# A change to a kernel

A Trainium2 kernel in raw Bass. Each change is traced through the code before it is run; then its result is given, and at the end why.

## The inputs

The reference program's inputs, by name, type and shape:

~~~text
L0_attn_x: float32 [16, 512, 256]
L0_attn_ln0_w: float32 [256]
L0_attn_ln0_b: float32 [256]
L0_attn_ln1_w: float32 [4, 256]
L0_attn_ln1_b: float32 [4, 256]
L0_attn_ln2_w: float32 [4, 256]
L0_attn_ln2_b: float32 [4, 256]
L0_attn_time_decay: float32 [4, 256]
L0_attn_time_first: float32 [4, 256]
L0_attn_tmk: float32 [4, 256]
L0_attn_tmv: float32 [4, 256]
L0_attn_tmr: float32 [4, 256]
L0_attn_Wk: float32 [4, 256, 256]
L0_attn_Wv: float32 [4, 256, 256]
L0_attn_Wr: float32 [4, 256, 256]
L0_attn_Wo: float32 [4, 256, 256]
L0_attn_cmk: float32 [4, 256]
L0_attn_cmr: float32 [4, 256]
L0_attn_Wck: float32 [4, 1024, 256]
L0_attn_Wcv: float32 [4, 256, 1024]
L0_attn_Wcr: float32 [4, 256, 256]
L0_ffn_Wc: float32 [256, 32, 4]
L0_ffn_bc: float32 [32, 4]
L0_ffn_W1: float32 [32, 4, 256, 32]
L0_ffn_b1: float32 [32, 4, 32]
L0_ffn_W2: float32 [32, 4, 256, 32]
L0_ffn_b2: float32 [32, 4, 256]
~~~

## The kernel

This version passes the check below. Parts that the changes do not touch are left out, as marked.

~~~python
import concourse.bass as bass
from concourse import mybir
from contextlib import ExitStack
F32 = mybir.dt.float32
F32R = mybir.dt.float32r
ALU = mybir.AluOpType
ACT = mybir.ActivationFunctionType
AX = mybir.AxisListType
P = 128
SEQS, T, C, F = 16, 512, 256, 1024
LAYERS = 4
CB, FB, TT = C // P, F // P, T // P
STEPS = LAYERS * SEQS
EPS = 1e-5
NEG = -1e38
(LN1W, LN1B, LN2W, LN2B, DECAY, FIRST, TMK, TMV, TMR, CMK, CMR) = range(11)
NPAR = 11
SLOTS = 5
PASSES = ((0, 0), (0, 1), (1, 0))
G = 32
E_, S_, EF = 32, 4, 32
ES = E_ * S_
CHUNKS = 2
CH = SEQS // CHUNKS
NG = CH * T // G
GT = P // G
OCT = 8
def later(count):
    return not isinstance(count, int) or count > 0
def held(dve, spare, sem, count):
    dve.wait_ge(sem, count)
    dve.memset(spare, 0.0)
def rwkv_moe(nc, x_in, ln0, par_in, kvr_in, wo_in, wck_in, wcr_in, wcv_in, ident_in,
             wc_in, bctie_in, w1_in, b1_in, w2_in, b2_in, out):
    outer = ExitStack()
    with outer:
        ident = outer.enter_context(nc.sbuf_tensor("ident", [P, P], F32))
        eps_pow = outer.enter_context(nc.sbuf_tensor("eps_pow", [P, TT], F32))
        x_mem = nc.dram_tensor("x_mem", (SEQS, T, C), F32, kind="Internal").ap()
        layers(nc, ident, eps_pow, x_mem, x_in, ln0, ident_in, par_in, kvr_in, wo_in, wck_in, wcr_in, wcv_in)
        experts(nc, ident, eps_pow, x_mem, x_in, wc_in, bctie_in, w1_in, b1_in, w2_in, b2_in, out)
def layers(nc, ident, eps_pow, x_mem, x_in, ln0, ident_in, par_in, kvr_in, wo_in, wck_in, wcr_in, wcv_in):
    ctx = ExitStack()
    with ctx:
        def sb(name, shape):
            return ctx.enter_context(nc.sbuf_tensor(name, shape, F32))
        def halves(name, shape):
            return [ctx.enter_context(nc.sbuf_tensor(name + end, shape, F32R)) for end in ("_hi", "_lo")]
        def sem(name):
            return ctx.enter_context(nc.semaphore(name))
        U = [P, CB, T]
# ... lines 52 to 84 left out
        pairs = [ctx.enter_context(nc.psum_tensor(f"pair{a}", [P, 2, 512], F32)) for a in range(4)]
# ... lines 86 to 119 left out
        def inside(n):
            return not isinstance(n, int) or 0 <= n < STEPS
        def pipeline(engine, step):
            step(0, True)
# ... lines 124 to 139 left out
            for i in range(STEPS - 2, STEPS + 2):
                step(i, False)
        def relieved(i, first):
            return first or isinstance(i, int) and i == SEQS - 2
        def slot(n):
            return x[:, bass.ds(n % SLOTS, 1), :, :].rearrange("p s t c -> p (s t) c")
        def col(which, n, cb):
            return par[:, which, bass.ds(n // SEQS, 1), cb]
        @block.sync
        def _(sp):
            def rows(mem, n):
                return mem[bass.ds(n % SEQS, 1)].rearrange("s (t p) c -> p (s t) c", p=P)
            def load(n, mem):
                if later(n):
                    sp.wait_ge(x_loaded, 16 * n)
                sp.dma_start(slot(n), rows(mem, n)).then_inc(x_loaded, 16)
            def weights(mem, l):
                return mem[bass.ds(l, 1)].rearrange("l p n -> (l p) n")
            def step(i, first, wide=None, kvr=None):
                if kvr is not None:
                    sp.wait_ge(kf_hi, 4 * SEQS * kvr - 8)
                    sp.wait_ge(kf_lo, 4 * SEQS * kvr - 8)
                    stage_kvr(kvr)
                if wide is not None and later(wide):
                    sp.wait_ge(kf_hi, 4 * SEQS * wide)
                    sp.wait_ge(kf_lo, 4 * SEQS * wide)
                if wide is not None:
                    if not later(wide):
                        sp.wait_ge(kvr_lo, 1)
                    sp.dma_start(whole[:].rearrange("p a b -> p (a b)"), weights(wck_in, wide)).then_inc(w_staged, 16)
                if inside(i + 2):
                    if inside(i - 3):
                        sp.wait_ge(x_stored, 16 * i - 32)
                    load(i + 2, x_in if first else x_mem)
                if wide is not None:
                    sp.wait_ge(w_hi, 2 * wide + 1)
                    sp.wait_ge(w_lo, 2 * wide + 1)
# ... lines 177 to 182 left out
            def stage_kvr(l):
                sp.dma_start(kvr_whole, weights(kvr_in, l)).then_inc(kvr_staged, 16)
            def out_weights(l):
                if later(l):
                    sp.wait_ge(wo_done, SEQS * l)
                sp.dma_start(wo_w[:].rearrange("p b c -> p (b c)"), weights(wo_in, l)).then_inc(wo_loaded, 16)
            def gate_weights(l):
                if later(l):
                    sp.wait_ge(cr_done, SEQS * l)
                sp.dma_start(wcr_w[:].rearrange("p b c -> p (b c)"), weights(wcr_in, l)).then_inc(cr_loaded, 16)
# ... lines 193 to 226 left out
        def _(pe):
            def kvr_of(k):
                return [half[:, k] for half in kvr_w]
            def channel_major_split(pair, w, inp, blocks, done):
                for j, m in enumerate(blocks):
                    for cb in range(CB):
                        for a, b in PASSES:
                            last = pe.matmul(pair[:, j, :], w[a][:, cb, m * P:(m + 1) * P], inp[b][:, cb, :],
                                             start=cb == 0 and a + b == 0, stop=cb == CB - 1 and (a, b) == PASSES[-1])
                last.then_inc(done, 1)
            def token_major_split(pair, inp, w, nb, tiles, done=None):
                for t in tiles:
                    for k in range(nb):
                        for a, b in PASSES:
                            last = pe.matmul(pair[:, t // 2, (t % 2) * C:(t % 2 + 1) * C], inp[a][:, k, t * P:(t + 1) * P],
                                             w[b][:, k, :], start=k == 0 and a + b == 0, stop=k == nb - 1 and (a, b) == PASSES[-1])
                if done is not None:
                    last.then_inc(done, 1)
            def token_major(pair, inp, w, nb, done):
                for t in range(TT):
                    for b in range(nb):
                        last = pe.matmul(pair[:, t // 2, (t % 2) * C:(t % 2 + 1) * C], inp[:, b, t * P:(t + 1) * P],
                                         w[:, b, :], start=b == 0, stop=b == nb - 1)
                last.then_inc(done, 1)
            def transposes(pair, a, n):
                pe.wait_ge(xn[a], n + 1)
                xt = xd[a][:].rearrange("p a b -> p (a b)").rearrange("p (t c) -> p t c", t=TT)
                for cb in range(CB):
                    for t in range(TT):
                        last = pe.transpose(pair[:, cb, t * P:(t + 1) * P], xt[:, t, cb * P:(cb + 1) * P], ident[:])
                last.then_inc(tr[a], 1)
            def step(i, first, wide=None, kvr=None):
                now, prev, old, nxt = inside(i), inside(i - 1), inside(i - 2), inside(i + 1)
                if now:
# ... lines 261 to 285 left out
                    pe.wait_ge(k_copied, i + 1)
                    pe.wait_ge(x_lo[2], i + 1)
                    channel_major_split(pairs[0], kvr_of(2), kvr_x[2], range(CB), r_done)
                if nxt:
                    if now:
                        pe.wait_ge(v_copied, i + 1)
                    transposes(pairs[1], 0, i + 1)
                if prev:
                    pe.wait_ge(cr_loaded, 16 * ((i - 1) // SEQS) + 16)
                    pe.wait_ge(mixed2, 2 * i)
                    pe.wait_ge(hs[1], i)
                    token_major(pairs[2], xr2, wcr_w, CB, cr_done)
                    pe.wait_ge(w_lo, 2 * ((i - 1) // SEQS) + 1)
                    pe.wait_ge(xk2_hi, i)
                    pe.wait_ge(xk2_lo, i)
                    if old:
                        pe.wait_ge(gated2, i - 1)
                    channel_major_split(pairs[3], wck_w, xk2h, (0, 1), ck_done)
                    if now:
                        pe.wait_ge(th_ready, i + 1)
                    channel_major_split(pairs[0], wck_w, xk2h, (2, 3), ck_done)
                    if nxt:
                        pe.wait_ge(hs[0], i + 2)
                    channel_major_split(pairs[1], wck_w, xk2h, (4, 5), ck_done)
                    pe.wait_ge(th2_ready, i)
                    channel_major_split(pairs[2], wck_w, xk2h, (6, 7), ck_done)
                if now:
                    pe.wait_ge(wo_loaded, 16 * (i // SEQS) + 16)
                    if prev:
                        pe.wait_ge(relu_done, 4 * (i - 1) + 1)
                    pe.wait_ge(rw_ready, i + 1)
                    token_major(pairs[3], rw, wo_w, CB, wo_done)
            pe.wait_ge(const_loaded, 32)
            transposes(pairs[1], 0, 0)
            pipeline(pe, step)
        @block.scalar
        def _(act):
            def affine(pair, a, n, ready):
                act.wait_ge(tr[a], n + 1)
                if later(n):
                    if a:
                        act.wait_ge(mixed2, 2 * n)
                    else:
                        act.wait_ge(mixed1, 3 * n)
                wi, bi = (LN2W, LN2B) if a else (LN1W, LN1B)
                for cb in range(CB):
                    last = act.activation(h[a][:, cb, 1:], pair[:, cb, :], ACT.Identity,
                                          bias=col(bi, n, cb), scale=col(wi, n, cb))
                last.then_inc(ready, 1)
            def relu(m, j, wide, kvr):
                act.wait_ge(ck_done, 4 * m + j + 1)
                if j >= 2 or later(m):
                    act.wait_ge(kf_lo, 4 * m + j - 1)
                if wide is not None and not j:
                    act.wait_ge(w_lo, 2 * wide + 2)
                if kvr is not None and not j:
                    act.wait_ge(kvr_lo, kvr + 1)
                act.activation(whole[:, j % 2, :], pairs[(j + 3) % 4][:].rearrange("p a b -> p (a b)"),
                               ACT.Relu).then_inc(relu_done, 1)
            def kf_high(m, j):
                act.wait_ge(squared, 4 * m + j + 1)
                if not j and later(m):
                    act.wait_ge(cv_done, m)
                act.activation(kf[0][:, 2 * j:2 * j + 2, :].rearrange("p a b -> p (a b)"), whole[:, j % 2, :],
                               ACT.Identity).then_inc(kf_hi, 1)
            def kvr_high(l):
                act.wait_ge(kvr_staged, 16 * l + 16)
                if later(l):
                    act.wait_ge(r_done, SEQS * l)
                act.activation(kvr_w[0][:].rearrange("p a b c -> p (a b c)"), kvr_whole, ACT.Identity).then_inc(kvr_hi, 1)
            def x_high(a, n):
                act.wait_ge(mixed1, 3 * n + a + 1)
                if later(n):
                    act.wait_ge((k_done, v_done, r_done)[a], n)
                act.activation(kvr_x[a][0][:], xkvr[a][:], ACT.Identity).then_inc(x_hi[a], 1)
            def weights_high(w, k, l, used):
                act.wait_ge(w_staged, 32 * l + 16 * k + 16)
                if later(l):
                    act.wait_ge(used, (SEQS if k else 4 * SEQS) * l)
                act.activation(w[0][:].rearrange("p a b -> p (a b)"), whole[:].rearrange("p a b -> p (a b)"),
                               ACT.Identity).then_inc(w_hi, 1)
            def step(i, first, wide=None, kvr=None):
                now, prev, nxt = inside(i), inside(i - 1), inside(i + 1)
                if now:
                    act.wait_ge(k_done, i + 1)
                    if prev:
                        act.wait_ge(rw_ready, i)
                    act.activation(k_sb[:], pairs[0][:], ACT.Identity).then_inc(k_copied, 1)
                    act.wait_ge(v_done, i + 1)
                    act.activation(v_sb[:], pairs[1][:], ACT.Identity).then_inc(v_copied, 1)
                if prev:
                    affine(pairs[2], 1, i - 1, hs[1])
                if now:
                    act.wait_ge(e1_arg, i + 1)
                    for cb in range(CB):
                        last = act.activation(e1b[:, cb, :], e1b[:, cb, :], ACT.Exp, bias=col(DECAY, i, cb))
                    last.then_inc(e1b_ready, 1)
                    act.wait_ge(e2_arg, i + 1)
                    act.activation(e2b[:], e2b[:], ACT.Exp).then_inc(e2b_ready, 1)
                    act.wait_ge(e12_arg, 2 * i + 2)
                    act.activation(e12[:], e12[:], ACT.Exp).then_inc(e12_ready, 1)
                if wide is not None:
                    weights_high(wck_w, 0, wide, ck_done)
                if prev:
                    act.wait_ge(mixed2, 2 * i - 1)
                    if later(i - 1):
                        act.wait_ge(ck_done, 4 * i - 4)
                    act.activation(xk2h[0][:], xk2[:], ACT.Identity).then_inc(xk2_hi, 1)
                if now:
                    act.wait_ge(r_done, i + 1)
                    act.activation(th[:], pairs[0][:], ACT.Tanh, scale=0.5).then_inc(th_ready, 1)
                if wide is not None:
                    weights_high(wcv_w, 1, wide, cv_done)
                if kvr is not None:
                    kvr_high(kvr)
                if nxt:
                    affine(pairs[1], 0, i + 1, hs[0])
                if now:
                    act.wait_ge(den_ready, i + 1)
                    den = e12[:, 0]
                    act.activation(den, den, ACT.Ln).then_inc(ln_ready, 1)
                    act.wait_ge(ln_ready, i + 1)
                    act.activation(den, den, ACT.Exp, scale=-1.0).then_inc(rden_ready, 1)
                if nxt:
                    x_high(0, i + 1)
                if prev:
                    relu(i - 1, 0, wide, kvr)
                    act.wait_ge(cr_done, i)
                    if inside(i - 2):
                        act.wait_ge(x_done, i - 1)
                    act.activation(th2[:],
                                   pairs[2][:].rearrange("p a b -> p (a b)"), ACT.Tanh, scale=0.5).then_inc(th2_ready, 1)
                if prev:
                    relu(i - 1, 1, wide, kvr)
                    kf_high(i - 1, 0)
                    kf_high(i - 1, 1)
                if nxt:
                    x_high(1, i + 1)
                if prev:
                    relu(i - 1, 2, wide, kvr)
                    relu(i - 1, 3, wide, kvr)
                    kf_high(i - 1, 2)
                    kf_high(i - 1, 3)
                if nxt:
                    x_high(2, i + 1)
            act.wait_ge(par_loaded, 16)
            act.activation(par[:, DECAY], par[:, DECAY], ACT.Exp).then_inc(par_exp, 1)
            act.wait_ge(par_ready, 1)
            act.wait_ge(edges, 5)
            kvr_high(0)
            affine(pairs[1], 0, 0, hs[0])
            for a in range(3):
                x_high(a, 0)
            pipeline(act, step)
        @block.gpsimd
        def _(pool):
            def power(a, n):
                pool.wait_ge(var[a], n + 1)
                pool.tensor_tensor(rstd[a][:], ve[a][:], eps_pow[:], ALU.pow).then_inc(rs[a], 1)
            def x_low(a, n):
                pool.wait_ge(x_hi[a], n + 1)
                pool.tensor_tensor(kvr_x[a][1][:], xkvr[a][:], kvr_x[a][0][:], ALU.subtract).then_inc(x_lo[a], 1)
            def diff(a, n):
                pool.wait_ge(hs[a], n + 1)
                pool.tensor_tensor(xd[a][:], h[a][:, :, 1:], h[a][:, :, 0:T], ALU.subtract).then_inc(ds_[a], 1)
            def kf_low(m, j):
                pool.wait_ge(kf_hi, 4 * m + j + 1)
                pool.tensor_tensor(kf[1][:, 2 * j:2 * j + 2, :].rearrange("p a b -> p (a b)"), whole[:, j % 2, :],
                                   kf[0][:, 2 * j:2 * j + 2, :].rearrange("p a b -> p (a b)"),
                                   ALU.subtract).then_inc(kf_lo, 1)
            def step(i, first, wide=None, kvr=None):
                if inside(i - 1):
                    power(1, i - 1)
                if inside(i) and first:
                    x_low(2, i)
                if inside(i):
                    pool.wait_ge(pp_ready, i + 1)
                    pool.wait_ge(x_lo[1], i + 1)
                    pool.tensor_tensor(e1b[:], pp[:, :, 0:T], pp[:, :, 1:], ALU.subtract).then_inc(e1_arg, 1)
                    pool.tensor_tensor(e2b[:], k_sb[:], pp[:, :, 1:], ALU.subtract).then_inc(e2_arg, 1)
                if inside(i + 1):
                    power(0, i + 1)
                if inside(i - 1):
                    diff(1, i - 1)
                if inside(i):
                    pool.wait_ge(e2b_ready, i + 1)
                    pool.wait_ge(v_copied, i + 1)
                    pool.wait_ge(e12_arg, 2 * i + 2)
                    pool.tensor_tensor(nd[:], e2b[:], v_sb[:], ALU.mult).then_inc(ev_ready, 1)
                    pool.wait_ge(e12_ready, i + 1)
                    pool.tensor_tensor(v_sb[:], v_sb[:], e12[:, 1], ALU.mult).then_inc(m2_ready, 1)
                if inside(i - 1):
                    pool.wait_ge(xk2_hi, i)
                    pool.tensor_tensor(xk2h[1][:], xk2[:], xk2h[0][:], ALU.subtract).then_inc(xk2_lo, 1)
                if inside(i + 1):
                    diff(0, i + 1)
                if first:
                    power(2, i + 2)
                if inside(i + 1):
                    x_low(0, i + 1)
                if first:
                    power(3, i + 2)
                if inside(i - 1):
                    kf_low(i - 1, 0)
                    kf_low(i - 1, 1)
                if inside(i + 1):
                    x_low(1, i + 1)
                if inside(i - 1):
                    kf_low(i - 1, 2)
                    if first:
                        pool.wait_ge(relu_done, 4 * i)
                        pool.tensor_tensor(whole[:, 1, :], whole[:, 1, :], whole[:, 1, :], ALU.mult).then_inc(squared, 1)
                    kf_low(i - 1, 3)
            pool.memset(eps_pow[:], -0.5).then_inc(const_set, 1)
            pool.wait_ge(const_set, 1)
            for n in range(2):
                power(2, n)
                power(3, n)
            power(0, 0)
            diff(0, 0)
            x_low(0, 0)
            x_low(1, 0)
            pipeline(pool, step)
        @block.vector
        def _(dve):
            def norm_stats(a, n):
                for t in range(TT):
                    last = dve.bn_stats(st[a][:, t, :], slot(n)[:, t, :])
                last.then_inc(stats[a], 1)
                held(dve, spare[:], stats[a], n + 1)
                for t in range(TT):
                    last = dve.bn_aggr(mv[a][:, t, :], st[a][:, t, :])
                last.then_inc(aggr[a], 1)
                dve.wait_ge(aggr[a], n + 1)
                dve.tensor_scalar(ve[a][:], mv[a][:, :, 1], EPS, None, ALU.add).then_inc(var[a], 1)
            def normalise(a, n, dst):
                dve.wait_ge(rs[a], n + 1)
                for t in range(TT):
                    last = dve.tensor_scalar(dst[:, t, :], slot(n)[:, t, :], mv[a][:, t, 0:1], rstd[a][:, t:t + 1],
                                             ALU.subtract, ALU.mult)
                last.then_inc(xn[a], 1)
            def rows(a):
                return xd[a][:].rearrange("p a b -> p (a b)").rearrange("p (t c) -> p t c", t=TT)
            def first_stats(n):
                held(dve, spare[:], x_loaded, 16 * n + 16)
                norm_stats(2, n)
            def first_norm(n):
                normalise(2, n, slot(n))
                held(dve, spare[:], xn[2], n + 1)
                norm_stats(3, n)
            def second_norm(n):
                normalise(3, n, slot(n))
                dve.wait_ge(xn[3], n + 1)
                dve.tensor_tensor(slot(n), slot(n), ln0_sb[:, 0:1, :].to_broadcast([P, TT, C]), ALU.mult).then_inc(scaled, 1)
                dve.wait_ge(scaled, n + 1)
                dve.tensor_tensor(slot(n), slot(n), ln0_sb[:, 1:2, :].to_broadcast([P, TT, C]), ALU.add).then_inc(x_first, 1)
            def mix(dst, a, which, n, ready):
                for cb in range(CB):
                    last = dve.scalar_tensor_tensor(dst[:, cb, :], xd[a][:, cb, :], col(which, n, cb), h[a][:, cb, 0:T],
                                                    ALU.mult, ALU.add)
                last.then_inc(ready, 1)
            def mix_k(n):
                dve.wait_ge(ds_[0], n + 1)
                mix(xkvr[0], 0, TMK, n, mixed1)
            def mix_vr(n):
                mix(xkvr[1], 0, TMV, n, mixed1)
                mix(xkvr[2], 0, TMR, n, mixed1)
            def kvr_low(l):
                dve.wait_ge(kvr_hi, l + 1)
                dve.tensor_tensor(kvr_w[1][:].rearrange("p a b c -> p (a b c)"), kvr_whole,
                                  kvr_w[0][:].rearrange("p a b c -> p (a b c)"), ALU.subtract).then_inc(kvr_lo, 1)
            def weights_low(w, k, l):
                dve.wait_ge(w_hi, 2 * l + k + 1)
                dve.tensor_tensor(w[1][:].rearrange("p a b -> p (a b)"), whole[:].rearrange("p a b -> p (a b)"),
                                  w[0][:].rearrange("p a b -> p (a b)"), ALU.subtract).then_inc(w_lo, 1)
            def square(m, j):
                dve.wait_ge(relu_done, 4 * m + j + 1)
                dve.tensor_tensor(whole[:, j % 2, :], whole[:, j % 2, :], whole[:, j % 2, :], ALU.mult).then_inc(squared, 1)
            def step(i, first, wide=None, kvr=None):
                now, prev, old, nxt = inside(i), inside(i - 1), inside(i - 2), inside(i + 1)
                if prev:
                    xs = slot(i - 1)
                    dve.wait_ge(wo_done, i)
                    pair = pairs[3][:].rearrange("p a (b c) -> p (a b) c", c=C)
                    dve.scalar_tensor_tensor(xs, pair, 0.5, xs, ALU.mult, ALU.add).then_inc(x_mid, 1)
                if old and not relieved(i, first):
                    square(i - 2, 3)
                if prev:
                    held(dve, spare[:], x_mid, i)
                    norm_stats(1, i - 1)
                if now:
                    dve.wait_ge(k_copied, i + 1)
                    for cb in range(CB):
                        last = dve.tensor_tensor_scan(pp[:, cb, 1:], col(DECAY, i, cb).to_broadcast([P, T]), k_sb[:, cb, :],
                                                      NEG, ALU.add, ALU.max)
                    last.then_inc(pp_ready, 1)
                if prev:
                    if inside(i - 2):
                        dve.wait_ge(cr_done, i - 1)
                    normalise(1, i - 1, rows(1))
                if now:
                    dve.wait_ge(pp_ready, i + 1)
                    dve.wait_ge(x_lo[0], i + 1)
                    for cb in range(CB):
                        last = dve.scalar_tensor_tensor(nd[:, cb, :], k_sb[:, cb, :], col(FIRST, i, cb), pp[:, cb, 0:T],
                                                        ALU.add, ALU.subtract)
                    last.then_inc(nd_ready, 1)
                if nxt:
                    if not first:
                        held(dve, spare[:], x_loaded, 16 * (i + 1) + 16)
                    else:
                        held(dve, spare[:], x_first, i + 2)
                    norm_stats(0, i + 1)
                if now:
                    dve.wait_ge(nd_ready, i + 1)
                    dve.tensor_scalar(e12[:, 0], nd[:], -1.0, 0.0, ALU.mult, ALU.min).then_inc(e12_arg, 1)
                    dve.tensor_scalar(e12[:, 1], nd[:], 0.0, None, ALU.min).then_inc(e12_arg, 1)
                if now and not first:
                    dve.wait_ge(x_hi[2], i + 1)
                    dve.tensor_tensor(kvr_x[2][1][:], xkvr[2][:], kvr_x[2][0][:], ALU.subtract).then_inc(x_lo[2], 1)
                if nxt:
                    if now:
                        dve.wait_ge(x_lo[2], i + 1)
                    normalise(0, i + 1, rows(0))
                if wide is not None:
                    weights_low(wck_w, 0, wide)
                if prev:
                    dve.wait_ge(ds_[1], i)
                    mix(xk2, 1, CMK, i - 1, mixed2)
                    mix(xr2, 1, CMR, i - 1, mixed2)
                if now:
                    dve.wait_ge(e1b_ready, i + 1)
                    dve.wait_ge(e2b_ready, i + 1)
                    for cb in range(CB):
                        last = dve.tensor_tensor_scan(bb[:, cb, 1:], e1b[:, cb, :], e2b[:, cb, :], 0.0, ALU.mult, ALU.add)
                    last.then_inc(states, 1)
                    dve.wait_ge(ev_ready, i + 1)
                    for cb in range(CB):
                        last = dve.tensor_tensor_scan(aa[:, cb, 1:], e1b[:, cb, :], nd[:, cb, :], 0.0, ALU.mult, ALU.add)
                    last.then_inc(states, 1)
                if old:
                    dve.wait_ge(cv_done, i - 1)
                    dve.wait_ge(th2_ready, i - 1)
                    t2 = th2[:].rearrange("p (t c) -> p t c", t=TT)
                    pair = pairs[3][:].rearrange("p a (b c) -> p (a b) c", c=C)
                    dve.scalar_tensor_tensor(t2, t2, 1.0, pair, ALU.add, ALU.mult).then_inc(gated2, 1)
                if now:
                    dve.wait_ge(e12_ready, i + 1)
                    dve.wait_ge(states, 2 * i + 2)
                    dve.tensor_tensor(aa[:, :, 0:T], aa[:, :, 0:T], e12[:, 0], ALU.mult).then_inc(m1_ready, 1)
                    dve.tensor_tensor(e12[:, 0], bb[:, :, 0:T], e12[:, 0], ALU.mult).then_inc(m3_ready, 1)
                    dve.wait_ge(m1_ready, i + 1)
                    dve.wait_ge(m2_ready, i + 1)
                    dve.tensor_tensor(num[:], aa[:, :, 0:T], v_sb[:], ALU.add).then_inc(num_ready, 1)
                    dve.wait_ge(m3_ready, i + 1)
                    dve.tensor_tensor(e12[:, 0], e12[:, 0], e12[:, 1], ALU.add).then_inc(den_ready, 1)
                if wide is not None:
                    weights_low(wcv_w, 1, wide)
                if kvr is not None:
                    kvr_low(kvr)
                if first:
                    first_stats(i + 2)
                if nxt:
                    mix_k(i + 1)
                if old:
                    xs = slot(i - 2)
                    dve.wait_ge(gated2, i - 1)
                    dve.scalar_tensor_tensor(xs, t2, 0.5, xs, ALU.mult, ALU.add).then_inc(x_done, 1)
                if now:
                    dve.wait_ge(th_ready, i + 1)
                    dve.wait_ge(num_ready, i + 1)
                    dve.scalar_tensor_tensor(num[:], th[:], 1.0, num[:], ALU.add, ALU.mult).then_inc(gated, 1)
                if first:
                    first_norm(i + 2)
                if prev:
                    square(i - 1, 0)
                if now:
                    dve.wait_ge(rden_ready, i + 1)
                    dve.wait_ge(gated, i + 1)
                    if prev:
                        dve.wait_ge(xk2_lo, i)
                    dve.tensor_tensor(rw[:], num[:], e12[:, 0], ALU.mult).then_inc(rw_ready, 1)
                if prev:
                    square(i - 1, 1)
                if nxt:
                    mix_vr(i + 1)
                if prev:
                    square(i - 1, 2)
                if first:
                    second_norm(i + 2)
            for a in range(2):
                dve.memset(h[a][:, :, 0:1], 0.0).then_inc(edges, 1)
            dve.memset(pp[:, :, 0:1], NEG).then_inc(edges, 1)
            dve.memset(aa[:, :, 0:1], 0.0).then_inc(edges, 1)
            dve.memset(bb[:, :, 0:1], 0.0).then_inc(edges, 1)
            dve.wait_ge(par_exp, 1)
            dve.tensor_scalar(par[:, DECAY], par[:, DECAY], -1.0, None, ALU.mult).then_inc(par_ready, 1)
            dve.wait_ge(const_loaded, 32)
            for n in range(2):
                first_stats(n)
                first_norm(n)
                second_norm(n)
            held(dve, spare[:], x_first, 1)
            norm_stats(0, 0)
            normalise(0, 0, rows(0))
            kvr_low(0)
            mix_k(0)
            mix_vr(0)
            pipeline(dve, step)
def experts(nc, ident, eps_pow, x_mem, x_in, wc_in, bctie_in, w1_in, b1_in, w2_in, b2_in, out):
    ROWS = E_ * NG // (TT * C)
    SPREAD = 2 * TT * C // (S_ * NG)
    ctx = ExitStack()
    with ctx:
        def sb(name, shape):
            return ctx.enter_context(nc.sbuf_tensor(name, shape, F32))
        def sem(name):
            return ctx.enter_context(nc.semaphore(name))
        spare = sb("spare_e", [P, 1])
        wc = sb("wc", [P, CB, ES])
        bct = sb("bct", [P, 1 + G])
        b1 = sb("b1", [P, E_])
        b2 = sb("b2", [P, C])
        st, mv = sb("st_e", [P, TT, 6]), sb("mv_e", [P, TT, 2])
        ve, rstd = sb("ve_e", [P, TT]), sb("rstd_e", [P, TT])
        xa = sb("xa", [P, ROWS, TT, C])
        gmax = sb("gmax", [P, T // G])
        perm = sb("perm", [P, CH, T])
        work = sb("work", [P, 2 * TT * C])
        xnT = work[:, 0:CB * T].rearrange("p (cb t) -> p cb t", cb=CB)
        pT = work[:, CB * T:CB * T + 2 * TT * ES].rearrange("p (b t es) -> p b t es", b=2, t=TT)
        spread = work[:].rearrange("p (b s n) -> p b s n", b=SPREAD, s=S_)
        res = work[:].rearrange("p (b g c) -> p b g c", b=2, g=GT)
        big = sb("big", [P, CB * ES * NG])
        perm_x = big[:].rearrange("p (cb es n) -> p cb es n", cb=CB, es=ES)
        res_t = big[:].rearrange("p (n cb es) -> p n cb es", cb=CB, es=ES)
        inner = sb("inner", [P, E_, NG])
        xi = inner[:].rearrange("p e n -> p (e n)").rearrange("p (b t c) -> p b t c", b=ROWS, t=TT)
        ring = sb("ring", [P, 2, OCT * C])
        w1 = ring[:].rearrange("p b (cb es f) -> p b cb es f", cb=CB, es=OCT * S_)
        w2 = ring[:].rearrange("p b (e c) -> p b e c", e=OCT)
        banks = [ctx.enter_context(nc.psum_tensor(f"bank{a}", [P, 512], F32)) for a in range(8)]
        x1_mem = nc.dram_tensor("x1_mem", (SEQS, T, C), F32, kind="Internal").ap()
        NOCT = E_ // OCT
        loaded, chunk_free = sem("loaded"), sem("chunk_free")
        xo_loaded, x1_done, x1_stored = sem("xo_loaded"), sem("x1_done"), sem("x1_stored")
        stats, aggr, var, rs, xn = sem("stats_e"), sem("aggr_e"), sem("var_e"), sem("rs_e"), sem("xn_e")
        trd, xT, lgd, lgs, gm, perm_ok = sem("trd"), sem("xT"), sem("lgd"), sem("lgs"), sem("gm"), sem("perm_ok")
        pTd, pTc = sem("pTd"), sem("pTc")
        gat = sem("gat")
        gat_act, gat_dve = sem("gat_act"), sem("gat_dve")
        w_loaded, w1d, inn = sem("w_loaded"), sem("w1d"), sem("inn")
        zeroed, spread_act, spread_dve = sem("zeroed"), sem("spread_act"), sem("spread_dve")
        w2d, res_act, res_dve = sem("w2d"), sem("res_act"), sem("res_dve")
        rtd, rc, od, fin = sem("rtd"), sem("rc"), sem("od"), sem("fin")
        xr_loaded, stored = sem("xr_loaded"), sem("stored")
        block = ctx.enter_context(nc.Block())
        def dram_rows(mem, n):
            return mem[bass.ds(n, 1)].rearrange("s (t p) c -> p (s t) c", p=P)
        B1 = E_ // 4
        C1 = E_ // 2
        TD = CH * TT
        @block.sync
        def _(sp):
            for dst, src in ((wc, wc_in), (bct, bctie_in), (b1, b1_in), (b2, b2_in)):
                sp.dma_start(dst[:], src).then_inc(loaded, 16)
            def fetch(c, s):
                n = CH * c + s
                if n:
                    sp.wait_ge(xo_loaded, 32 * n)
                sp.dma_start(xa[:, s % ROWS], dram_rows(x_mem, n)).then_inc(xo_loaded, 16)
                sp.dma_start(xi[:, s % ROWS], dram_rows(x_in, n)).then_inc(xo_loaded, 16)
            def fetch_x1(c, s):
                n = CH * c + s
                if n:
                    sp.wait_ge(xr_loaded, 16 * n)
                sp.dma_start(xa[:, s % ROWS], dram_rows(x1_mem, n)).then_inc(xr_loaded, 16)
            def weights(mem, c, k, q):
                if c or k:
                    sp.wait_ge(w_loaded, 16 * (2 * NOCT * c + k))
                sp.dma_start(ring[:, k % 2], mem[q]).then_inc(w_loaded, 16)
            for c in range(CHUNKS):
                if c == 0:
                    for s in range(ROWS):
                        fetch(c, s)
                    weights(w1_in, c, 0, 0)
                    weights(w1_in, c, 1, 1)
                for s in range(CH):
                    n = CH * c + s
                    sp.wait_ge(x1_done, n + 1)
                    if n:
                        sp.wait_ge(x1_stored, 16 * n)
                    sp.dma_start(dram_rows(x1_mem, n), xa[:, s % ROWS]).then_inc(x1_stored, 16)
                    if s + ROWS < CH:
                        sp.wait_ge(gat, 2 * n + 2)
                        sp.wait_ge(x1_stored, 16 * n + 16)
                        fetch(c, s + ROWS)
                sp.wait_ge(xn, CH * c + CH)
                for k in range(2, 2 * NOCT):
                    if k < NOCT + 2:
                        sp.wait_ge(w1d, B1 * c + (k - 1) * (OCT // 4))
                    else:
                        sp.wait_ge(w2d, C1 * c + (k - 1 - NOCT) * (OCT // 2))
                    weights(w1_in if k < NOCT else w2_in, c, k, k % NOCT)
                sp.wait_ge(x1_stored, 16 * (CH * c + CH))
                for s in range(ROWS):
                    fetch_x1(c, s)
                if c + 1 < CHUNKS:
                    sp.wait_ge(w2d, C1 * (c + 1))
                    weights(w1_in, c + 1, 0, 0)
                    weights(w1_in, c + 1, 1, 1)
                for s in range(CH):
                    n = CH * c + s
                    sp.wait_ge(fin, TT * n + TT)
                    if n:
                        sp.wait_ge(stored, 16 * n)
                    sp.dma_start(dram_rows(out, n), xa[:, s % ROWS]).then_inc(stored, 16)
                    if s + ROWS < CH:
                        sp.wait_ge(stored, 16 * n + 16)
                        fetch_x1(c, s + ROWS)
                    elif c + 1 < CHUNKS:
                        sp.wait_ge(stored, 16 * n + 16)
                        fetch(c + 1, s + ROWS - CH)
            sp.wait_ge(stored, 16 * SEQS)
        @block.gpsimd
        def _(pool):
            with pool.Fori(0, SEQS) as n:
                pool.wait_ge(var, n + 1)
                pool.tensor_tensor(rstd[:], ve[:], eps_pow[:], ALU.pow).then_inc(rs, 1)
        @block.tensor
        def _(pe):
            pe.wait_ge(loaded, 64)
            def transpose_norm(c, s):
                n = CH * c + s
                pe.wait_ge(xn, n + 1)
                if s:
                    pe.wait_ge(xT, n)
                for cb in range(CB):
                    for t in range(TT):
                        last = pe.transpose(banks[cb][:, t * P:(t + 1) * P], xi[:, s % ROWS, t, cb * P:(cb + 1) * P], ident[:])
                last.then_inc(trd, 1)
            def logits(c, s):
                n = CH * c + s
                pe.wait_ge(xT, n + 1)
                if s:
                    pe.wait_ge(lgs, n)
                for cb in range(CB):
                    last = pe.matmul(banks[2][:], wc[:, cb, :], xnT[:, cb, :], start=cb == 0, stop=cb == CB - 1)
                last.then_inc(lgd, 1)
            def transpose_perm(c, s):
                n = CH * c + s
                pe.wait_ge(perm_ok, n + 1)
                if s:
                    pe.wait_ge(pTc, n)
                for t in range(TT):
                    last = pe.transpose(banks[3][:, t * P:(t + 1) * P], perm[:, s, t * P:(t + 1) * P], ident[:])
                last.then_inc(pTd, 1)
            def gather(c, s, r):
                k = 2 * s + r
                if r == 0:
                    pe.wait_ge(pTc, CH * c + s + 1)
                if k:
                    pe.wait_ge(gat_act, 2 * CH * c + k)
                    pe.wait_ge(gat_dve, 2 * CH * c + k)
                for t in range(2):
                    for g in range(GT):
                        for cb in range(CB):
                            last = pe.matmul(banks[4 + g][:, (t * CB + cb) * ES:(t * CB + cb + 1) * ES],
                                             xi[G * g:G * g + G, s % ROWS, 2 * r + t, cb * P:(cb + 1) * P],
                                             pT[G * g:G * g + G, s % 2, 2 * r + t, :], start=True, stop=True,
                                             tile_position=(G * g, 0))
                last.then_inc(gat, 1)
            with pe.Fori(0, CHUNKS) as c:
                pe.wait_ge(chunk_free, c + 1)
                transpose_norm(c, 0)
                logits(c, 0)
                transpose_perm(c, 0)
                for s in range(CH):
                    if s + 1 < CH:
                        transpose_norm(c, s + 1)
                    gather(c, s, 0)
                    if s + 1 < CH:
                        logits(c, s + 1)
                    gather(c, s, 1)
                    if s + 1 < CH:
                        transpose_perm(c, s + 1)
                pe.wait_ge(gat_act, 2 * CH * (c + 1))
                pe.wait_ge(gat_dve, 2 * CH * (c + 1))
                for q in range(B1):
                    if q % (OCT // 4) == 0:
                        pe.wait_ge(w_loaded, 16 * (2 * NOCT * c + q // (OCT // 4)) + 16)
                    if q >= 4:
                        pe.wait_ge(inn, E_ * c + 4 * (q - 3))
                    for j in range(4):
                        e = 4 * q + j
                        for cb in range(CB):
                            for s in range(S_):
                                last = pe.matmul(banks[4 + q % 4][EF * s:EF * s + EF, j * NG:(j + 1) * NG],
                                                 w1[:, (e // OCT) % 2, cb, (e % OCT) * S_ + s, :],
                                                 perm_x[:, cb, e * S_ + s, :], start=cb == 0, stop=cb == CB - 1,
                                                 tile_position=(0, EF * s))
                    last.then_inc(w1d, 1)
# ... lines 888 to 904 left out
                def back(t):
                    if t >= 2:
                        pe.wait_ge(rc, 2 * (TD * c + t - 1))
                    for g in range(GT):
                        for cb in range(CB):
                            last = pe.transpose(banks[2 * (t % 2) + g // 2][:, ((g % 2) * CB + cb) * P:((g % 2) * CB + cb + 1) * P],
                                                res_t[:, GT * t + g, cb, :], ident[:])
                    last.then_inc(rtd, 1)
# ... lines 913 to 928 left out
                def channels(s):
                    n = CH * c + s
                    act.wait_ge(trd, n + 1)
                    if s:
                        act.wait_ge(lgd, n)
                    for cb in range(CB):
                        last = act.activation(xnT[:, cb, :], banks[cb][:], ACT.Identity)
                    last.then_inc(xT, 1)
                def perm_rows(s):
                    act.wait_ge(pTd, CH * c + s + 1)
                    if s >= 2:
                        act.wait_ge(gat, 2 * (CH * c + s) - 2)
                    act.activation(pT[:, s % 2], banks[3][:].rearrange("p (t es) -> p t es", t=TT), ACT.Identity).then_inc(pTc, 1)
# ... lines 942 to 956 left out
                def spread_low(e):
                    act.wait_ge(inn, E_ * c + e + 1)
                    for s in range(S_ // 2):
                        last = act.activation(spread[EF * s:EF * s + EF, e % SPREAD, s, :], inner[EF * s:EF * s + EF, e, :],
                                              ACT.Identity)
                    last.then_inc(spread_act, 1)
# ... lines 963 to 997 left out
                def choose(s):
                    n = CH * c + s
                    dve.wait_ge(lgd, n + 1)
                    l3 = perm[:, s, :].rearrange("p (n t) -> p n t", t=G)
                    dve.scalar_tensor_tensor(l3, banks[2][:].rearrange("p (n t) -> p n t", t=G), bct[:, 0:1],
                                             bct[:, 1:].unsqueeze(1).to_broadcast([P, T // G, G]), ALU.add, ALU.add)\
                       .then_inc(lgs, 1)
                    dve.wait_ge(lgs, n + 1)
                    dve.tensor_reduce(gmax[:], l3, AX.X, ALU.max).then_inc(gm, 1)
                    dve.wait_ge(gm, n + 1)
                    dve.tensor_tensor(l3, l3, gmax[:].unsqueeze(2).to_broadcast([P, T // G, G]), ALU.is_equal).then_inc(perm_ok, 1)
# ... lines 1009 to 1029 left out
                def spread_high(e):
                    dve.wait_ge(inn, E_ * c + e + 1)
                    for s in range(S_ // 2, S_):
                        last = dve.tensor_copy(spread[EF * s:EF * s + EF, e % SPREAD, s, :], inner[EF * s:EF * s + EF, e, :])
                    last.then_inc(spread_dve, 1)
# ... lines 1035 to 1044 left out
                def add(t):
                    if t % TT == 0:
                        dve.wait_ge(xr_loaded, 16 * (CH * c + t // TT) + 16)
                    dve.wait_ge(od, TD * c + t + 1)
                    xs = xa[:, (t // TT) % ROWS, t % TT, :]
                    dve.tensor_tensor(xs, xs, banks[4 + t % 2][:, 0:C], ALU.add).then_inc(fin, 1)
# ... lines 1051 to 1063 left out
def kernel(**inputs):
# ... lines 1065 to 1069 left out
    def cols(v):
        return v.reshape(LAYERS, CB, P).transpose(2, 0, 1)
    def rows(v, nb):
        l, o, i = v.shape
        return v.transpose(0, 2, 1).reshape(l, nb, P, o).transpose(0, 2, 1, 3).reshape(l, P, nb * o)
# ... lines 1075 to 1096 left out
    for n, v in arrays.items():
        arrays[n] = v = np.ascontiguousarray(v)
        args[n] = nc.dram_tensor(n, v.shape, mybir.dt.from_np(v.dtype), kind="ExternalInput").ap()
    args["out"] = nc.dram_tensor("out", (SEQS, T, C), F32, kind="ExternalOutput").ap()
# ... lines 1101 to 1104 left out
~~~

## The check

Each version is built for the chip and then run in the instruction-level simulator with its race detector on. The run must end, and the outputs must be finite and agree with the reference within bounds. A version can fail by a data race, a semaphore race, a deadlock, NaN or inf, wrong values, a read of memory that it has not written, or a refusal by the build. The simulator fills memory that was never written with NaN and refuses most reads of bytes that still belong to an earlier tile.

## Change 1, to the kernel above

~~~diff
--- before.py
+++ after.py
@@ -483,11 +483,11 @@
                     power(2, i + 2)
                 if inside(i + 1):
                     x_low(0, i + 1)
-                if first:
-                    power(3, i + 2)
                 if inside(i - 1):
                     kf_low(i - 1, 0)
                     kf_low(i - 1, 1)
+                if first:
+                    power(3, i + 2)
                 if inside(i + 1):
                     x_low(1, i + 1)
                 if inside(i - 1):
@@ -591,9 +591,10 @@
                                                         ALU.add, ALU.subtract)
                     last.then_inc(nd_ready, 1)
                 if nxt:
-                    if not first:
+                    if not relieved(i, first):
                         held(dve, spare[:], x_loaded, 16 * (i + 1) + 16)
                     else:
+                        second_norm(i + 1)
                         held(dve, spare[:], x_first, i + 2)
                     norm_stats(0, i + 1)
                 if now:
@@ -655,8 +656,6 @@
                     dve.wait_ge(th_ready, i + 1)
                     dve.wait_ge(num_ready, i + 1)
                     dve.scalar_tensor_tensor(num[:], th[:], 1.0, num[:], ALU.add, ALU.mult).then_inc(gated, 1)
-                if first:
-                    first_norm(i + 2)
                 if prev:
                     square(i - 1, 0)
                 if now:
@@ -667,12 +666,12 @@
                     dve.tensor_tensor(rw[:], num[:], e12[:, 0], ALU.mult).then_inc(rw_ready, 1)
                 if prev:
                     square(i - 1, 1)
+                if first:
+                    first_norm(i + 2)
                 if nxt:
                     mix_vr(i + 1)
                 if prev:
                     square(i - 1, 2)
-                if first:
-                    second_norm(i + 2)
             for a in range(2):
                 dve.memset(h[a][:, :, 0:1], 0.0).then_inc(edges, 1)
             dve.memset(pp[:, :, 0:1], NEG).then_inc(edges, 1)
@@ -684,7 +683,7 @@
             for n in range(2):
                 first_stats(n)
                 first_norm(n)
-                second_norm(n)
+            second_norm(0)
             held(dve, spare[:], x_first, 1)
             norm_stats(0, 0)
             normalise(0, 0, rows(0))
~~~

### Trace

1. Hunks in order.
 - Pool step: `power(3, i + 2)` moves from before `kf_low(i - 1, 0)` to after `kf_low(i - 1, 1)`. It touches ve[3], rstd[3], var[3] and rs[3].
 - Vector step, `nxt` branch: the test becomes `relieved(i, first)`, and `second_norm(i + 1)` comes before the x_first hold. It touches slot(i+1), mv[3], rstd[3], xn[3], scaled and x_first.
 - `first_norm(i + 2)` leaves its place after the gated op.
 - `first_norm(i + 2)` reappears after `square(i - 1, 1)`, and the late `second_norm(i + 2)` goes.
 - Prologue: the loop over n = 0, 1 keeps `first_stats(n)` and `first_norm(n)`. `second_norm(0)` runs once, after the loop.

2. Does every sequence still get its second norm once, in order? The prologue gives 0. Step 0 gives 1 and step 13 gives 14. Step 14 gives 15 if it is an integer step with `i == SEQS - 2`. The middle of `pipeline` is left out. Under that layout x_first reaches i+2 at step i, which `held(dve, spare[:], x_first, i + 2)` asks for: 2 at step 0 and 16 at step 14. The count is consistent.

3. Can the moved Pool instruction close a cycle? At step 5, `kf_low(4, 1)` needs kf_hi 18, thus squared 18, from `square(4, 1)`. That square stands before `first_norm(7)` and needs nothing from power(3, 7). `first_norm(7)` waits rs[2] ≥ 8, and power(2, 7) is still ahead of the kf_low calls. `mix_vr(6)` follows first_norm, whose norm_stats waits only on vector semaphores. `x_low(1, 6)` comes after power(3, 7). `second_norm(7)`, at step 6, waits rs[3] ≥ 8, which Pool posts during step 5. No cycle is seen here.

4. Are the single mv[3] and rstd[3] safe in steady state? At step 5, `second_norm(6)` reads both through `normalise(3, ...)`, then waits `xn[3], n + 1`. Later `first_norm(7)` writes st[3], mv[3] and ve[3]. power(3, 7) waits var[3] ≥ 8, which follows those reads. The loop body keeps reader before writer.

5. Does the prologue keep that alternation? By hand:
 - `first_norm(0)`: mv[3] and ve[3] hold sequence 0, and var[3] = 1. Pool runs power(3, 0): rstd[3] holds sequence 0, and rs[3] = 1.
 - `first_stats(1)`, then `first_norm(1)`: `dve.bn_aggr(mv[a][:, t, :], ...)` with a = 3 overwrites mv[3], ve[3] takes sequence 1, and var[3] = 2.
 - `second_norm(0)`: `dve.wait_ge(rs[a], n + 1)` asks rs[3] ≥ 1, then `normalise` reads `mv[a][:, t, 0:1]` and `rstd[a][:, t:t + 1]`.
 Neither access has an index by n, so mv[3] holds the means of sequence 1 when sequence 0 is normalised. The values are wrong on every schedule.

6. What orders rstd[3]? Pool's prologue runs power(2, 0), power(3, 0), power(2, 1), power(3, 1). The last waits `var[a], n + 1`, that is var[3] ≥ 2, which is posted before `second_norm(0)`. It then writes rstd[3] and makes rs[3] = 2. The vector read waits only for rs[3] ≥ 1, already met by power(3, 0). No vector event after the read stands before power(3, 1), and no wait for 2 stands before the read. The two engines have separate instruction streams, synchronised only by semaphores, as the Trainium skill's big-picture page states. The write and the read of rstd[3] are therefore unordered.

7. Could the old prologue have had this gap? There `second_norm(0)` read rstd[3] before `first_norm(1)` posted var[3] = 2, so power(3, 1) waited behind the read. The move removes exactly that edge. The overwrite of ve[3] is different: `first_norm(1)` begins with a wait for rs[2] ≥ 2, posted by power(2, 1) behind power(3, 0) on Pool, over the same partitions per core. That pair is not the fault relied on here.

8. Is rs[3] a semaphore race? Only Pool increments it, in sequence, and the threshold of 1 is met by the first increment. The fault is in the memory access.

9. Weighing: the shared rstd[3] is written by `power(3, 1)` while `normalise(3, 0, ...)` may read it, and the race detector should meet this in the prologue. Wrong values for sequence 0 would show only in the final comparison. Shapes, operands and space do not change, so a build refusal is unlikely. The forecast is a data race on rstd[3], with wrong values behind it.

Verdict before the run: it fails with a data race (chance of passing: 3 in 100).

### Result

The version failed with a data race.

~~~text
RaceCondition: Single-core race (core 0)
WRITE(rstd3) without proper synchronization with prior op READ(rstd3) which is DVE instruction #59, but this WRITE is only synchronized with DVE instructions through #58.
Prior Instruction I-6544 : DVE TensorScalarPtr wait:S[rstd3_ready]>=1 out=[dt.float32@x_set:[[5120, 128], [1, 256]]] in=[dt.float32@x_set:[[5120, 128], [1, 256]], dt.float32@mv3_set:[[8, 128], [1, 1]], dt.float32@rstd3_set:[[4, 128], [1, 1]]] op0=AluOpType.subtract reverse0=False op1=AluOpType.mult reverse1=False apply_transpose=False is_tensor_scalar_addr=False is_scalar_tensor_tensor=False is_tensor_tensor_scan=False negate_second_output=False 
Current Instruction I-5802 :  PL TensorTensor wait:S[var3]>=2 out=[dt.float32@rstd3_set:[[4, 128], [1, 4]]] in=[dt.float32@ve3_set:[[4, 128], [1, 4]], dt.float32@eps_pow_set:[[4, 128], [1, 4]]] op=AluOpType.pow  update:S[rstd3_ready]++1
~~~

## Trying a fix

Steps 5 and 6 found it: DVE #59 is `normalise(3, 0, ...)` reading rstd3 after rstd3_ready>=1, and Pool I-5802, waiting var3>=2, is `power(3, 1)`. The repair must finish `second_norm(0)` before `first_norm(1)`, which also preserves mv3 and leaves `second_norm(1)` to step 0.

~~~diff
--- before.py
+++ after.py
@@ -684,5 +684,6 @@
                 first_stats(n)
                 first_norm(n)
-            second_norm(0)
+                if n == 0:
+                    second_norm(n)
             held(dve, spare[:], x_first, 1)
             norm_stats(0, 0)
~~~

Now `second_norm(0)` waits for xn3 before `first_norm(1)` overwrites mv3 and raises var3 to 2, so `power(3, 1)` follows both reads. Pool posts rs3 = 1 before `power(2, 1)`, so no cycle arises, and `x_first` still has one increment per sequence. The remaining risk is the unprinted middle of `pipeline`, or a second fault in the moved steps; the trace of steady state looks sound, so passing is likely. Chance of passing: 90 in 100.

The patched version passed the check.

The run confirms that the patched prologue meets no race and gives values within bounds; the patched version was not run on a chip. The patch cures the fault: the read now precedes var[3] = 2, and mv[3] still belongs to sequence 0. All of `second_norm(0)` first is more than the fault asks: only the reads in `normalise(3, 0, ...)` need to come before the writes for sequence 1. In the prologue the patch restores the order of the kernel above for sequence 0: `first_stats(1)`, which uses set 2, again follows the wait for rs[3]. The moved Pool and Vector lines stay, but no run tested them alone.

## Why change 1 failed

The deciding rule comes from the code and the message: the last reader of a single buffer must stand before the signal that frees its writer. Before the change, the loop's `second_norm(n)` at the end of each pass kept that order. A chip would be harmed too: mv[3] is wrong on every schedule, and by the Trainium skill's big-picture page engines synchronise only through semaphores.

The trace in hindsight. The forecast was right, by the real cause. Step 6 decided it, and step 5 rightly found the overwrite of mv[3], a second fault that the patched version does not have; no run showed its wrong values.

Step 2 rested on the left-out middle of `pipeline`. The patched version keeps the moved `power(3, i + 2)` and the deferred `second_norm(i + 1)`, and its pass bears out steps 3 and 4 in the simulator.

To carry over. When one stage of a software pipeline is deferred, replay the prologue for each single buffer: the last reader of item n must stand before the write of item n + 1 and, where another engine writes it, before the increment that lets that engine write.
